# Reordering of three engine streams: expert index loads on the tensor engine, and residual add, input split and projection stages in the Mamba pipeline

A Trainium2 kernel in raw Bass, reviewed for correctness before it was run.

## The reference

~~~python
import numpy as np
import jax
import jax.numpy as jnp
def _softmax(x, axis=-1):
    return jax.nn.softmax(x, axis=axis)
def _gelu(x):
    return jax.nn.gelu(x, approximate=True)
def _silu(x):
    return jax.nn.silu(x)
def _sigmoid(x):
    return jax.nn.sigmoid(x)
def _layernorm(x, axis=-1, eps=1e-05):
    m = jnp.mean(x, axis=axis, keepdims=True)
    v = jnp.var(x, axis=axis, keepdims=True)
    return (x - m) / jnp.sqrt(v + eps)
def _scatter_add(tgt, idx, src, axis=0):
    return tgt.at[idx].add(src)
def _segment_sum(src, seg, n):
    return jax.ops.segment_sum(src, seg, n)
kernel_name = 'mk_prb_d1_jaxref_r4_476f96'
def setup_inputs(seed: int=0):
    np.random.seed(seed)
    _w = jnp.asarray
    def _L0_attn_setup():
        import jax, jax.numpy as jnp
        import numpy as np
        D_MODEL = 512
        D_STATE = 128
        D_CONV = 4
        EXPAND = 2
        HEADDIM = 64
        NGROUPS = 1
        CHUNK = 64
        D_INNER = EXPAND * D_MODEL
        NHEADS = D_INNER // HEADDIM
        HG = NHEADS // NGROUPS
        CONV_DIM = D_INNER + 2 * NGROUPS * D_STATE
        D_IN_PROJ = 2 * D_INNER + 2 * NGROUPS * D_STATE + NHEADS
        BATCH = 2
        SEQLEN = 512
        EPS = 1e-05
        def _mamba2(u, in_proj_w, conv_w, conv_b, dt_bias, A_log, D_skip, norm_w, out_proj_w):
            b, l, _ = u.shape
            nc = l // CHUNK
            zxbcdt = u @ in_proj_w.T
            z = zxbcdt[..., :D_INNER]
            xBC = zxbcdt[..., D_INNER:D_INNER + CONV_DIM]
            dt = jax.nn.softplus(zxbcdt[..., D_INNER + CONV_DIM:] + dt_bias)
            xp = jnp.pad(xBC, ((0, 0), (D_CONV - 1, 0), (0, 0)))
            conv = conv_b + sum((conv_w[:, k] * xp[:, k:k + l, :] for k in range(D_CONV)))
            xBC = jax.nn.silu(conv)
            x = xBC[..., :D_INNER].reshape(b, l, NHEADS, HEADDIM)
            Bm = xBC[..., D_INNER:D_INNER + NGROUPS * D_STATE].reshape(b, l, NGROUPS, D_STATE)
            Cm = xBC[..., D_INNER + NGROUPS * D_STATE:].reshape(b, l, NGROUPS, D_STATE)
            A = -jnp.exp(A_log)
            xc = x.reshape(b, nc, CHUNK, NGROUPS, HG, HEADDIM)
            dtc = dt.reshape(b, nc, CHUNK, NGROUPS, HG)
            Bc = Bm.reshape(b, nc, CHUNK, NGROUPS, D_STATE)
            Cc = Cm.reshape(b, nc, CHUNK, NGROUPS, D_STATE)
            dA = jnp.transpose(dtc * A.reshape(NGROUPS, HG), (0, 3, 4, 1, 2))
            dA_cs = jnp.cumsum(dA, axis=-1)
            seg = dA_cs[..., :, None] - dA_cs[..., None, :]
            tri = jnp.tril(jnp.ones((CHUNK, CHUNK), bool))
            Lmat = jnp.where(tri, jnp.exp(seg), 0.0)
            xdt = xc * dtc[..., None]
            CB = jnp.einsum('bclgn,bcsgn->bcgls', Cc, Bc)
            Y_diag = jnp.einsum('bcgls,bgHcls,bcsgHp->bclgHp', CB, Lmat, xdt)
            decay_states = jnp.exp(dA_cs[..., -1:] - dA_cs)
            states = jnp.einsum('bcsgn,bgHcs,bcsgHp->bcgHpn', Bc, decay_states, xdt)
            chunk_decay = jnp.exp(dA_cs[..., -1])
            def step(carry, inp):
                st, dec = inp
                return (carry * dec[..., None, None] + st, carry)
            _, prev = jax.lax.scan(step, jnp.zeros_like(states[:, 0]), (jnp.moveaxis(states, 1, 0), jnp.moveaxis(chunk_decay, -1, 0)))
            prev = jnp.moveaxis(prev, 0, 1)
            Y_off = jnp.einsum('bclgn,bcgHpn,bgHcl->bclgHp', Cc, prev, jnp.exp(dA_cs))
            y = (Y_diag + Y_off).reshape(b, l, NHEADS, HEADDIM) + x * D_skip[None, None, :, None]
            y = y.reshape(b, l, D_INNER)
            y = y * jax.nn.silu(z)
            yg = y.reshape(b, l, NGROUPS, D_INNER // NGROUPS)
            yg = yg * jax.lax.rsqrt(jnp.mean(yg * yg, axis=-1, keepdims=True) + EPS)
            y = yg.reshape(b, l, D_INNER) * norm_w
            return y @ out_proj_w.T
        ks = jax.random.split(jax.random.key(seed), 8)
        u = jax.random.normal(ks[0], (BATCH, SEQLEN, D_MODEL), jnp.float32)
        in_proj_w = jax.random.normal(ks[1], (D_IN_PROJ, D_MODEL), jnp.float32) * D_MODEL ** (-0.5)
        conv_w = jax.random.normal(ks[2], (CONV_DIM, D_CONV), jnp.float32) * D_CONV ** (-0.5)
        conv_b = jax.random.normal(ks[3], (CONV_DIM,), jnp.float32) * 0.1
        dt = jnp.exp(jax.random.uniform(ks[4], (NHEADS,), jnp.float32) * (np.float32(np.log(0.1)) - np.float32(np.log(0.001))) + np.float32(np.log(0.001)))
        dt = jnp.clip(dt, 0.0001, None)
        dt_bias = dt + jnp.log(-jnp.expm1(-dt))
        A_log = jnp.log(jax.random.uniform(ks[5], (NHEADS,), jnp.float32, minval=1.0, maxval=16.0))
        D_skip = jnp.ones((NHEADS,), jnp.float32)
        norm_w = jnp.ones((D_INNER,), jnp.float32)
        out_proj_w = jax.random.normal(ks[6], (D_MODEL, D_INNER), jnp.float32) * D_INNER ** (-0.5)
        return dict(u=u, in_proj_w=in_proj_w, conv_w=conv_w, conv_b=conv_b, dt_bias=dt_bias, A_log=A_log, D_skip=D_skip, norm_w=norm_w, out_proj_w=out_proj_w)
    _L0_attn_in = _L0_attn_setup()
    def _L0_ffn_setup():
        import jax, jax.numpy as jnp
        import numpy as np
        TOP_K = 2
        def moe_forward(x, w_gate_router, w_gate_proj, w_up_proj, w_down_proj):
            E = w_gate_router.shape[0]
            scores = jnp.einsum('bsd,ed->bse', x, w_gate_router)
            topk_scores, topk_idx = jax.lax.top_k(scores, TOP_K)
            topk_probs = jax.nn.softmax(topk_scores, axis=-1)
            weights = jnp.sum(topk_probs[..., None] * jax.nn.one_hot(topk_idx, E, dtype=x.dtype), axis=-2)
            gate = jnp.einsum('bsd,efd->bsef', x, w_gate_proj)
            up = jnp.einsum('bsd,efd->bsef', x, w_up_proj)
            hidden = jax.nn.silu(gate) * up
            out = jnp.einsum('bsef,edf,bse->bsd', hidden, w_down_proj, weights)
            return out
        key = jax.random.key(seed)
        k1, k2, k3, k4, k5 = jax.random.split(key, 5)
        B, S, D, E, F = (2, 256, 512, 8, 192)
        scale_in = 1.0 / np.sqrt(D)
        scale_ff = 1.0 / np.sqrt(F)
        return {'x': jax.random.normal(k1, (B, S, D), dtype=jnp.float32), 'w_gate_router': jax.random.normal(k2, (E, D), dtype=jnp.float32) * scale_in, 'w_gate_proj': jax.random.normal(k3, (E, F, D), dtype=jnp.float32) * scale_in, 'w_up_proj': jax.random.normal(k4, (E, F, D), dtype=jnp.float32) * scale_in, 'w_down_proj': jax.random.normal(k5, (E, D, F), dtype=jnp.float32) * scale_ff}
    _L0_ffn_in = _L0_ffn_setup()
    _d = {'L0_attn_u': _L0_attn_in['u'], 'L0_attn_in_proj_w': _L0_attn_in['in_proj_w'], 'L0_attn_conv_w': _L0_attn_in['conv_w'], 'L0_attn_conv_b': _L0_attn_in['conv_b'], 'L0_attn_dt_bias': _L0_attn_in['dt_bias'], 'L0_attn_A_log': _L0_attn_in['A_log'], 'L0_attn_D_skip': _L0_attn_in['D_skip'], 'L0_attn_norm_w': _L0_attn_in['norm_w'], 'L0_attn_out_proj_w': _L0_attn_in['out_proj_w'], 'L0_ffn_w_gate_router': _L0_ffn_in['w_gate_router'], 'L0_ffn_w_gate_proj': _L0_ffn_in['w_gate_proj'], 'L0_ffn_w_up_proj': _L0_ffn_in['w_up_proj'], 'L0_ffn_w_down_proj': _L0_ffn_in['w_down_proj']}
    _x0 = _d['L0_attn_u']
    _d['L0_attn_u'] = jax.random.normal(jax.random.fold_in(jax.random.key(seed), 1), (1, 2048, 512), dtype=_x0.dtype)
    del _x0
    return _d
def reference(L0_attn_u, L0_attn_in_proj_w, L0_attn_conv_w, L0_attn_conv_b, L0_attn_dt_bias, L0_attn_A_log, L0_attn_D_skip, L0_attn_norm_w, L0_attn_out_proj_w, L0_ffn_w_gate_router, L0_ffn_w_gate_proj, L0_ffn_w_up_proj, L0_ffn_w_down_proj):
    def _L0_attn_ref(u, in_proj_w, conv_w, conv_b, dt_bias, A_log, D_skip, norm_w, out_proj_w):
        import jax, jax.numpy as jnp
        import numpy as np
        D_MODEL = 512
        D_STATE = 128
        D_CONV = 4
        EXPAND = 2
        HEADDIM = 64
        NGROUPS = 1
        CHUNK = 64
        D_INNER = EXPAND * D_MODEL
        NHEADS = D_INNER // HEADDIM
        HG = NHEADS // NGROUPS
        CONV_DIM = D_INNER + 2 * NGROUPS * D_STATE
        D_IN_PROJ = 2 * D_INNER + 2 * NGROUPS * D_STATE + NHEADS
        BATCH = 2
        SEQLEN = 512
        EPS = 1e-05
        def _mamba2(u, in_proj_w, conv_w, conv_b, dt_bias, A_log, D_skip, norm_w, out_proj_w):
            b, l, _ = u.shape
            nc = l // CHUNK
            zxbcdt = u @ in_proj_w.T
            z = zxbcdt[..., :D_INNER]
            xBC = zxbcdt[..., D_INNER:D_INNER + CONV_DIM]
            dt = jax.nn.softplus(zxbcdt[..., D_INNER + CONV_DIM:] + dt_bias)
            xp = jnp.pad(xBC, ((0, 0), (D_CONV - 1, 0), (0, 0)))
            conv = conv_b + sum((conv_w[:, k] * xp[:, k:k + l, :] for k in range(D_CONV)))
            xBC = jax.nn.silu(conv)
            x = xBC[..., :D_INNER].reshape(b, l, NHEADS, HEADDIM)
            Bm = xBC[..., D_INNER:D_INNER + NGROUPS * D_STATE].reshape(b, l, NGROUPS, D_STATE)
            Cm = xBC[..., D_INNER + NGROUPS * D_STATE:].reshape(b, l, NGROUPS, D_STATE)
            A = -jnp.exp(A_log)
            xc = x.reshape(b, nc, CHUNK, NGROUPS, HG, HEADDIM)
            dtc = dt.reshape(b, nc, CHUNK, NGROUPS, HG)
            Bc = Bm.reshape(b, nc, CHUNK, NGROUPS, D_STATE)
            Cc = Cm.reshape(b, nc, CHUNK, NGROUPS, D_STATE)
            dA = jnp.transpose(dtc * A.reshape(NGROUPS, HG), (0, 3, 4, 1, 2))
            dA_cs = jnp.cumsum(dA, axis=-1)
            seg = dA_cs[..., :, None] - dA_cs[..., None, :]
            tri = jnp.tril(jnp.ones((CHUNK, CHUNK), bool))
            Lmat = jnp.where(tri, jnp.exp(seg), 0.0)
            xdt = xc * dtc[..., None]
            CB = jnp.einsum('bclgn,bcsgn->bcgls', Cc, Bc)
            Y_diag = jnp.einsum('bcgls,bgHcls,bcsgHp->bclgHp', CB, Lmat, xdt)
            decay_states = jnp.exp(dA_cs[..., -1:] - dA_cs)
            states = jnp.einsum('bcsgn,bgHcs,bcsgHp->bcgHpn', Bc, decay_states, xdt)
            chunk_decay = jnp.exp(dA_cs[..., -1])
            def step(carry, inp):
                st, dec = inp
                return (carry * dec[..., None, None] + st, carry)
            _, prev = jax.lax.scan(step, jnp.zeros_like(states[:, 0]), (jnp.moveaxis(states, 1, 0), jnp.moveaxis(chunk_decay, -1, 0)))
            prev = jnp.moveaxis(prev, 0, 1)
            Y_off = jnp.einsum('bclgn,bcgHpn,bgHcl->bclgHp', Cc, prev, jnp.exp(dA_cs))
            y = (Y_diag + Y_off).reshape(b, l, NHEADS, HEADDIM) + x * D_skip[None, None, :, None]
            y = y.reshape(b, l, D_INNER)
            y = y * jax.nn.silu(z)
            yg = y.reshape(b, l, NGROUPS, D_INNER // NGROUPS)
            yg = yg * jax.lax.rsqrt(jnp.mean(yg * yg, axis=-1, keepdims=True) + EPS)
            y = yg.reshape(b, l, D_INNER) * norm_w
            return y @ out_proj_w.T
        return _mamba2(u, in_proj_w, conv_w, conv_b, dt_bias, A_log, D_skip, norm_w, out_proj_w)
    def _L0_ffn_ref(x, w_gate_router, w_gate_proj, w_up_proj, w_down_proj):
        import jax, jax.numpy as jnp
        import numpy as np
        TOP_K = 2
        def moe_forward(x, w_gate_router, w_gate_proj, w_up_proj, w_down_proj):
            E = w_gate_router.shape[0]
            scores = jnp.einsum('bsd,ed->bse', x, w_gate_router)
            topk_scores, topk_idx = jax.lax.top_k(scores, TOP_K)
            topk_probs = jax.nn.softmax(topk_scores, axis=-1)
            weights = jnp.sum(topk_probs[..., None] * jax.nn.one_hot(topk_idx, E, dtype=x.dtype), axis=-2)
            gate = jnp.einsum('bsd,efd->bsef', x, w_gate_proj)
            up = jnp.einsum('bsd,efd->bsef', x, w_up_proj)
            hidden = jax.nn.silu(gate) * up
            out = jnp.einsum('bsef,edf,bse->bsd', hidden, w_down_proj, weights)
            return out
        return moe_forward(x, w_gate_router, w_gate_proj, w_up_proj, w_down_proj)
    x = L0_attn_u
    xn = _layernorm(x, axis=-1)
    x = x + _L0_attn_ref(xn, L0_attn_in_proj_w, L0_attn_conv_w, L0_attn_conv_b, L0_attn_dt_bias, L0_attn_A_log, L0_attn_D_skip, L0_attn_norm_w, L0_attn_out_proj_w) + _L0_ffn_ref(xn, L0_ffn_w_gate_router, L0_ffn_w_gate_proj, L0_ffn_w_up_proj, L0_ffn_w_down_proj)
    return x
_drawn_inputs = setup_inputs
def setup_inputs(seed=0):
    import zlib
    import numpy as np
    out = dict(_drawn_inputs(seed))
    spreads = {'L0_attn_D_skip': (1.0, 0.2), 'L0_attn_norm_w': (1.0, 0.2)}
    factors = {}
    for name, (base, spread) in spreads.items():
        noise = np.random.default_rng([zlib.crc32(name.encode()), seed]).standard_normal(out[name].shape)
        drawn = base * np.exp(spread * noise) if base else spread * noise
        out[name] = jnp.asarray(drawn.astype(out[name].dtype))
    for name, factor in factors.items():
        out[name] = (out[name] * factor).astype(out[name].dtype)
    return out
~~~

## The kernel before

This version passed the check below.

Parts that the change does not touch are left out, as marked.

~~~python
from contextlib import ExitStack
import concourse.bass as bass
from concourse import mybir
ALU = mybir.AluOpType
ACT = mybir.ActivationFunctionType
AX = mybir.AxisListType
F32 = mybir.dt.float32
F32R = mybir.dt.float32r
BF16 = mybir.dt.bfloat16
U32 = mybir.dt.uint32
I32 = mybir.dt.int32
P = 128
TOKENS, D = 2048, 512
KD = D // P
INNER, STATE, HEADS, HD, TAPS = 1024, 128, 16, 64, 4
XB = INNER // P
CB = XB + 2
E, F = 8, 192
FH = F // 2
T = TOKENS // P
G = T // 2
GT = 2 * P
C = HEADS + E
J = 2 * T + E
SIZES = {F32: 4, F32R: 4, BF16: 2, U32: 4, I32: 4}
ROW = {}
for _name, _n in (("rank", E), ("full", T), ("before", E * E), ("tile", J), ("iota", P), ("tok_tile", 2 * T)):
    ROW[_name] = slice(sum(s.stop - s.start for s in ROW.values()), sum(s.stop - s.start for s in ROW.values()) + _n)
ROW_N = max(s.stop for s in ROW.values())
EPS = 1e-5
BIG = 1.0e30
# ... lines 32 to 41 left out
def block(nc, x, w_in, w_dtr, w_out, conv_w, conv_b, dt_bias, a_log, d_skip, norm_w,
          w_gu, w_down, ident_in, tri_in, stri_in, row_in, part_in, out):
    ctx = ExitStack()
    with ctx:
        def sem(name):
            return ctx.enter_context(nc.semaphore(name))
        def dram(name, shape):
            return nc.dram_tensor(name, shape, F32, kind="Internal").ap()
# ... lines 50 to 61 left out
        slot_u = lasting("slot_u", [P, 2, T], U32)
        prob = lasting("prob", [P, 2, T])
        idx = lasting("idx", [P, J], U32)
        eidx = lasting("eidx", [1, J], I32)
# ... lines 66 to 77 left out
        with nc.Block() as engines:
            front_parts = front(nc, Area(nc, lasting.at, top - weights_size), sem, x, w_dtr, dt_bias, a_log,
                                w_gu, w_down, ident_in, tri_in, stri_in, row_in, part_in, xn_d, xt_d, cs_d,
                                ident, tri, cs_tok, dt_tok, slot_u, prob, idx, eidx, guh, gul, dh, dl, odd_stage, front_done)
            expert_parts = experts(nc, Area(nc, lasting.at + PRE * slice_size, top - weights_size), sem, w_in, win_stage, stage_in,
                                   xn_d, y_d, ident, idx, eidx, guh, gul, dh, dl, front_done)
# ... lines 84 to 89 left out
        mamba(nc, Area(nc, lasting.at + (KD - 1) * slice_size, top), lasting.at, win_stage, stage_in, sem, x, w_in, w_out, conv_w, conv_b, d_skip,
              norm_w, xt_d, cs_d, y_d, ident, tri, cs_tok, dt_tok, slot_u, prob, out)
PRE = 2
CR = 1
# ... lines 94 to 108 left out
def static(i, *values):
    return isinstance(i, int) and i in values
def front(nc, area, sem, x, w_dtr_in, dt_bias, a_log, w_gu, w_down, ident_in, tri_in, stri_in, row_in, part_in,
          xn_d, xt_d, cs_d, ident, tri, cs_tok, dt_tok, slot_u, prob, idx, eidx, guh, gul, dh, dl,
          odd_stage, front_done):
    with ExitStack() as ctx:
        sb = area
        def pb(name, shape):
            return ctx.enter_context(nc.psum_tensor(name, shape, F32))
        row = sb("row", [P, ROW_N])
        part = sb("part", [P, 1])
        stri = sb("stri", [P, P])
        stats = [sb(f"stats{i}", [P, 2, 6]) for i in range(2)]
# ... lines 122 to 202 left out
        NQ = T // 2
# ... lines 204 to 206 left out
        def sync(sp):
# ... lines 208 to 214 left out
            sp.dma_start(stri[:, :], stri_in).then_inc(consts_in, 16)
            sp.dma_start(part[:, :], part_in).then_inc(consts_in, 16)
            sp.dma_start(xin[1][:, :, :], xr[1]).then_inc(x_in[1], 16)
            def body(q, par):
# ... lines 219 to 253 left out
        def scalar(act):
            act.wait_ge(consts_in, 16 * 8)
            act.activation(a_bc[:, :], alog_bc[:, :], ACT.Exp).then_inc(a_done, 1)
            def body(q, par, r):
                act.wait_ge(w_in[par], r * 32 + 32)
                act.copy(guh[:, bass.ds(q, 1), :, :].rearrange("p e k n -> p (e k) n"), gur[par][:, :, :]
                         ).then_inc(w_hi, 1)
                act.copy(dh[:, bass.ds(q, 1), :, :].rearrange("p e k n -> p (e k) n"), dr[par][:, :, :]
                         ).then_inc(w_hi, 1)
                if not static(q, 0):
# ... lines 264 to 278 left out
        def vector(dve):
# ... lines 280 to 297 left out
            def projected(q):
                dve.wait_ge(r_done, q + 1 + CR)
                dve.tensor_copy(rt[:, :], pr[:, :]).then_inc(rt_done, 1)
                dve.wait_ge(rtr_done, q + 1)
                dve.tensor_copy(rr[:, bass.ds(q * 2, 2), :], prt[:, :, :]).then_inc(rr_done, 1)
            def body(q, par, r):
                dve.wait_ge(rstd_done, q + 1)
# ... lines 305 to 311 left out
                dve.wait_ge(w_hi, q * 2 + 2)
                dve.tensor_tensor(gul[:, bass.ds(q, 1), :, :].rearrange("p e k n -> p (e k) n"), gur[par][:, :, :],
                                  guh[:, bass.ds(q, 1), :, :].rearrange("p e k n -> p (e k) n").bitcast(F32),
                                  ALU.subtract).then_inc(w_lo, 1)
                dve.tensor_tensor(dl[:, bass.ds(q, 1), :, :].rearrange("p e k n -> p (e k) n"), dr[par][:, :, :],
                                  dh[:, bass.ds(q, 1), :, :].rearrange("p e k n -> p (e k) n").bitcast(F32),
                                  ALU.subtract).then_inc(w_lo, 1)
                if not static(q, 0):
# ... lines 320 to 428 left out
            route.step(dve.tensor_tensor(gt[:, :, 0:E], tiles[:, :].unsqueeze(1).broadcast_to([P, E, E]),
                                         row[:, ROW["before"]].rearrange("p (a b) -> p a b", a=E), ALU.mult))
            time.after()
            time.step(dve.tensor_scalar(prob[:, 0, :], i1[:, :], 0.5, None, ALU.mult))
            route.after()
            route.step(dve.tensor_reduce(base[:, :], gt[:, :, 0:E], AX.X, ALU.add))
            time.after()
            time.step(dve.tensor_tensor(prob[:, 1, :], prob[:, 0, :], m2[:, :], ALU.mult))
            route.after()
            route.step(dve.tensor_tensor(end[:, :], base[:, :], tiles[:, :], ALU.add))
# ... lines 439 to 470 left out
            dve.tensor_tensor(who[:, :, 0:J], in_tile[:, :, :],
                              row[:, ROW["tok_tile"]].unsqueeze(2).broadcast_to([P, n2, J]), ALU.mult)
            dve.tensor_scalar(who[:, :, J:2 * J], in_tile[:, :, :], part[:, 0:1], None, ALU.mult).then_inc(who_done, 1)
            dve.wait_ge(tok_done, 1)
            route.step(dve.tensor_scalar(tokf[:, :], ptok[:, 0:J], float(P), None, ALU.mult))
# ... lines 476 to 532 left out
def experts(nc, area, sem, w_in, win_stage, stage_in, xn_d, y_d, ident, idx, eidx, guh, gul, dh, dl, front_done):
    with ExitStack() as ctx:
        sb = area
        def pb(name, shape):
            return ctx.enter_context(nc.psum_tensor(name, shape, F32))
# ... lines 538 to 578 left out
        def gpsimd(pool):
# ... lines 580 to 582 left out
            def body(j, par, r):
                pool.wait_ge(xtr, j + CR - 1) if not static(j, 0) else None
                pool.tensor_copy(ic[par][:, :], idx[:, bass.ds(j, 1)]).then_inc(ic_done, 1)
                pool.wait_ge(ic_done, j + 1)
                pool.sem_inc(ic_ready, 1)
                pool.indirect_dma_start(xg[par][:, :], None, xn_d,
                                        bass.IndirectOffsetOnAxis(ap=ic[par][:, 0:1], axis=0)).then_inc(xg_in[par], 16)
            by_twos(pool, J, body)
        def scalar(act):
# ... lines 592 to 631 left out
                dve.tensor_tensor(h[:, :], hg[:, :], pg[par][:, F:2 * F], ALU.mult).then_inc(h_done, 1)
                if not static(j, J - 1):
                    low(j + 1, 1 - par)
                dve.wait_ge(h_hi, j + 1)
                dve.tensor_tensor(hl[par][:, :, :], ph[par][:, :, :], hh[par][:, :, :].bitcast(F32),
                                  ALU.subtract).then_inc(h_lo, 1)
            low(0, 0)
            by_twos(dve, J, body)
        def tensor(pe):
            pe.sem_inc(xtr, CR)
            pe.sem_inc(down, CR)
            pe.wait_ge(front_done, 1)
            def turn(j, par, r):
                pe.wait_ge(xg_in[par], r * 16 + 16)
                pe.wait_ge(x_lo, j - 1 + CR) if not static(j, 0) else None
                for k in range(KD):
                    tr = pe.transpose(px[par][:, k, :], xg[par][:, k * P:(k + 1) * P], ident[:, :])
                tr.then_inc(xtr, 1)
            def of(ww, e, k):
                return ww[:, bass.ds(e, 1), k, :].rearrange("p e n -> p (e n)")
            def gate_up(j, par, e):
                pe.wait_ge(x_lo, j + 1 + CR)
                pe.wait_ge(h_done, j + 1)
                n = 0
                for xx, ww in ((xgh, guh), (xgh, gul), (xgl, guh)):
                    for k in range(KD):
                        mm = pe.matmul(pg[par][:, :], xx[par][:, k, :], of(ww, e, k), start=n == 0, stop=n == 11)
                        n += 1
                mm.then_inc(gu, 1)
            def down_product(j, par, e):
                pe.wait_ge(h_lo, j + 3)
                pe.wait_ge(y_done, j - 1 + CR) if not static(j, 0) else None
                n = 0
                for xx, ww in ((hh, dh), (hh, dl), (hl, dh)):
                    for k in range(2):
                        mm = pe.matmul(pd[par][:, :], xx[par][:, k, :], of(ww, e, k), start=n == 0, stop=n == 5)
                        n += 1
                mm.then_inc(down, 1)
            def turn_hidden(j, par):
                pe.wait_ge(h_done, j + 3)
                pe.wait_ge(h_lo, j + 1)
                for k in range(2):
                    tr = pe.transpose(ph[par][:, k, :], h[:, k * FH:(k + 1) * FH], ident[:, :])
                tr.then_inc(htr, 1)
            def expert_of(j):
                return pe.value_load(eidx[0:1, bass.ds(j, 1)], min_val=0, max_val=E - 1)
            def body(j, par, r):
                gate_up(j, par, expert_of(j))
                if not static(j, J - 1):
                    turn(j + 1, 1 - par, r + par)
                if not static(j, 0):
                    down_product(j - 1, 1 - par, expert_of(j - 1))
                turn_hidden(j, par)
            turn(0, 0, 0)
            by_twos(pe, J, body)
            down_product(J - 1, 1, expert_of(J - 1))
        return {"sync": sync, "gpsimd": gpsimd, "scalar": scalar, "vector": vector, "tensor": tensor}
def mamba(nc, area, stage_at, win_stage, stage_in, sem, x, w_in, w_out_in, conv_w_in, conv_b_in, d_skip_in, norm_w_in,
          xt_d, cs_d, y_d, ident, tri, cs_tok, dt_tok, slot_u, prob, out):
    NX, NZ = CB // 2, XB // 2
    PAIRS = ((True, 0), (True, 1), (True, 2), (False, 0), (True, 3), (True, 4), (False, 1), (False, 2), (False, 3))
    NP = len(PAIRS)
    assert NP == NX + NZ
    TAKEN = ((0, 1, 2, 3), (4, 5, 6, 7, 8))
    with ExitStack() as ctx:
        sb = area
        def pb(name, shape):
            return ctx.enter_context(nc.psum_tensor(name, shape, F32))
        wlast = sb("wlast", [P, (CB + XB) * P])
        wraw = [win_stage[:, k, :] for k in range(KD - 1)] + [wlast[:, :]]
        over = Area(nc, stage_at, sb.at)
        m = [over(f"m{i}", [P, HEADS, P]) for i in range(2)]
        xdt = over("xdt", [P, XB, 2, HD])
        xdd = over("xdd", [P, XB, 2, HD])
        y = over("y", [P, XB, P])
        ysq = over("ysq", [P, XB, P])
        xl1 = over("xl1", [P, KD, GT], F32R)
        wh = sb("wh", [P, KD, (CB + XB) * P], F32R)
        wl = sb("wl", [P, KD, (CB + XB) * P], F32R)
        wo = sb("wo", [P, XB, D])
        conv_w = sb("conv_w", [P, CB, TAPS])
        conv_b = sb("conv_b", [P, CB])
        d_skip = sb("d_skip", [P, XB])
        norm_w = sb("norm_w", [P, XB])
        ones = sb("ones", [P, 1])
        nhalf = sb("nhalf1", [P, 1])
        xh = [sb(f"xh{i}", [P, KD, GT], F32R) for i in range(2)]
        xl = [sb("xl0", [P, KD, GT], F32R), xl1]
        HALO = TAPS - 1
        raw = sb("raw", [P, CB, HALO + GT])
        xs = [sb(f"xs{i}", [P, CB, GT]) for i in range(2)]
        zs = [sb(f"zs{i}", [P, XB, GT]) for i in range(2)]
        tx = [sb(f"tx{i}", [P, 2, GT]) for i in range(2)]
        e2 = sb("e2", [P, XB, P])
        cst = [sb(f"cst{i}", [P, HEADS]) for i in range(2)]
        dec = [sb(f"dec{i}", [P, HEADS]) for i in range(2)]
        cd = [sb(f"cd{i}", [P, HEADS]) for i in range(2)]
        btok = sb("btok", [P, P])
        cbm = sb("cbm", [P, P])
        carry = sb("carry", [P, XB, 2, HD])
        var = sb("var", [P, 1])
        rstd = sb("rstdy", [P, 1])
        res = sb("res", [P, D])
        ya = [sb(f"ya{i}", [P, D]) for i in range(2)]
        pwt = sb("pwt", [P, 2])
        sidx = sb("sidx", [P, 2], U32)
        o = sb("o", [P, D])
# ... lines 739 to 753 left out
        e2_in = sem("e2_in")
        res_in = sem("res_in")
        ya_in = [sem(f"ya_in{i}") for i in range(2)]
        sidx_done = sem("sidx_done")
        sidx_ready = sem("sidx_ready")
        pw_done = sem("pw_done")
        ra_done = sem("ra_done")
        in_full = sem("in_full")
        inx_free = sem("inx_free")
# ... lines 763 to 797 left out
        rstd_done = sem("rstd_done_m")
        res_done = sem("res_done")
        o_done = sem("o_done")
        o_out = sem("o_out")
# ... lines 802 to 807 left out
        def _(sp):
# ... lines 809 to 831 left out
            def body(g, par):
                for c in range(2):
                    t = g * 2 + c
                    if not static(t, T - 1):
                        sp.wait_ge(ydiag, t * 2 + CR)
                        load_decays(t + 1, 1 - c)
                    if c == 0 and not static(g, G - 2, G - 1):
                        sp.wait_ge(in_full, g * NP + NP + CR)
                        load_x(g + 2, par)
                    elif c == 0 and static(g, G - 2):
                        sp.wait_ge(in_full, g * NP + NP + CR)
                        sp.sem_inc(xg_in[par], 16)
                    sp.wait_ge(yadd, t + CR)
                    load_decays2(t)
                    if not static(t, 0):
                        store(t - 1)
                    sp.dma_start(res[:, :], x_t[t]).then_inc(res_in, 16)
            body(0, 0)
            body(1, 1)
# ... lines 851 to 858 left out
        def _(pool):
# ... lines 860 to 875 left out
            def body(g, par):
                for c in range(2):
                    t = g * 2 + c
                    first = static(t, 0)
                    pool.wait_ge(xdt_done, t * 2 + 2 + CR)
                    pool.wait_ge(dec_done, t + 1 + CR)
                    pool.wait_ge(st, t + CR)
                    pool.tensor_tensor(xdd[:, :, :, :], xdt[:, :, :, :],
                                       dec[c][:, :].rearrange("p (a b) -> p b a", a=2).unsqueeze(3)
                                       .broadcast_to([P, XB, 2, HD]), ALU.mult).then_inc(xdd_done, 1)
                    if not first:
                        sums(t - 1)
                    if not first:
                        pool.wait_ge(res_done, t + CR)
                    pool.tensor_copy(sidx[:, :], slot_u[:, :, bass.ds(t, 1)].rearrange("p k t -> p (k t)")
                                     ).then_inc(sidx_done, 1)
                    pool.wait_ge(sidx_done, t + 1)
                    pool.sem_inc(sidx_ready, 1)
                    for n in range(2):
                        pool.indirect_dma_start(ya[n][:, :], None, y_d, bass.IndirectOffsetOnAxis(ap=sidx[:, n:n + 1], axis=0)
                                                ).then_inc(ya_in[n], 16)
                    if not first:
                        factor(t - 1)
                    pool.wait_ge(yoff, t * 2 + 2 + CR)
# ... lines 900 to 912 left out
            factor(T - 1)
        def stage_act(act, g, n, par):
            convolved, i = PAIRS[n]
            act.wait_ge(in_full, g * NP + n + 1 + CR)
# ... lines 917 to 929 left out
            convolved, i = PAIRS[n - 1]
            if n and convolved:
                act.wait_ge(ctap, g * (3 * CB) + 6 * i + 6 + CR)
                if i >= 2 or not static(g, 0):
                    act.wait_ge(xs_done, g * NX + i - 1 + CR)
                act.activation(tx[i % 2][:, :, :], xs[par][:, 2 * i:2 * i + 2, :], ACT.Tanh).then_inc(txd, 1)
        def stage_dve(dve, g, n, par):
# ... lines 937 to 952 left out
            convolved, i = PAIRS[n - 1]
            if n and convolved:
                dve.wait_ge(txd, g * NX + i + 1)
                xx = xs[par][:, 2 * i:2 * i + 2, :]
                dve.scalar_tensor_tensor(out=xx, in0=tx[i % 2][:, :, :], scalar=1.0, in1=xx, op0=ALU.add,
                                         op1=ALU.mult).then_inc(xs_done, 1)
        def split_act(act, g, par, r):
            act.wait_ge(xg_in[par], r * 16 + 16)
            act.copy(xh[par][:, :, :], xl[par][:, :, :].bitcast(F32)).then_inc(xh_done, 1)
        def split_dve(dve, g, par):
            dve.wait_ge(xh_done, g + 1)
            dve.tensor_tensor(xl[par][:, :, :], xl[par][:, :, :].bitcast(F32), xh[par][:, :, :].bitcast(F32),
# ... lines 965 to 983 left out
        def _(act):
            for s in (inx_free, btok_done, dec_done, me, e2_done, ysqd):
                act.sem_inc(s, CR)
            for k in range(KD):
                act.wait_ge(stage_in, 16 * PRE) if k < PRE else act.wait_ge(w_in_s[k - PRE], 16)
                act.copy(wh[:, k, :], wraw[k]).then_inc(w_hi, 1)
            split_act(act, 0, 0, 0)
            act.wait_ge(prep, 4)
            def decay_factors(t, c):
                act.wait_ge(dsub, t + 1)
                if not static(t, 0):
                    act.wait_ge(cdec, t - 1 + CR)
                act.activation(dec[c][:, :], dec[c][:, :], ACT.Exp)
                act.activation(cd[c][:, :], m[c][:, :, P - 1], ACT.Exp).then_inc(dec_done, 1)
                act.wait_ge(dec_done, t + 1 + CR)
            def kernel_part(t, c, part, parts):
                for h in range(HEADS * part // parts, HEADS * (part + 1) // parts):
                    act.activation(m[c][:, h, :], m[c][:, h, :], ACT.Relu, bias=cst[c][:, h:h + 1],
                                   scale=-1.0).then_inc(seg, 1)
                if part == parts - 1:
                    act.wait_ge(seg, t * HEADS + HEADS)
                    act.activation(m[c][:, :, :], m[c][:, :, :], ACT.Exp, scale=-1.0).then_inc(me, 1)
            def square(t):
                act.wait_ge(ygate, t + 1 + CR)
                act.wait_ge(ss, t + CR)
                act.activation(ysq[:, :, :], y[:, :, :], ACT.Square).then_inc(ysqd, 1)
            for n in range(NP):
                stage_act(act, 0, n, 0)
                if n == 3:
                    split_act(act, 1, 1, 0)
                    decay_factors(0, 0)
                if n > 3:
                    kernel_part(0, 0, n - 4, NP - 4)
            def body(g, par, r):
                for c in range(2):
                    t = g * 2 + c
                    taken = TAKEN[c] if not static(g, G - 1) else ()
                    more = not static(t, T - 1)
                    act.wait_ge(btr, t + 1)
                    act.wait_ge(st, t + CR)
                    act.copy(btok[:, :], pk[:, 0, :]).then_inc(btok_done, 1)
                    for n in taken[:1]:
                        stage_act(act, g + 1, n, 1 - par)
                    act.wait_ge(e2_in, t * 32 + 32)
                    act.activation(e2[:, :, :], e2[:, :, :], ACT.Exp).then_inc(e2_done, 1)
                    if more:
                        decay_factors(t + 1, 1 - c)
                        kernel_part(t + 1, 1 - c, 0, 4)
                    if not static(t, 0):
                        square(t - 1)
                    for part in range(1, 4):
                        for n in taken[part:part + 1]:
                            stage_act(act, g + 1, n, 1 - par)
                        if more:
                            kernel_part(t + 1, 1 - c, part, 4)
                    if c == 1 and taken:
                        split_act(act, g + 2, par, r + 1)
                    for n in taken[4:]:
                        stage_act(act, g + 1, n, 1 - par)
            by_twos(act, G, body)
            square(T - 1)
        @block.vector
        def _(dve):
            for s in (inz_free, xs_done, xdt_done, cbm_done, m_done, ye, yd, cadd, var_done, o_done, ctap, res_done):
                dve.sem_inc(s, CR)
            dve.sem_inc(o_out, 16)
            dve.memset(ones[:, :], 1.0).then_inc(prep, 1)
            dve.memset(carry[:, :, :, :], 0.0).then_inc(prep, 1)
            for k in range(KD):
                dve.wait_ge(w_hi, k + 1)
                dve.tensor_tensor(wl[:, k, :], wraw[k], wh[:, k, :].bitcast(F32), ALU.subtract).then_inc(w_lo, 1)
            split_dve(dve, 0, 0)
            dve.memset(raw[:, :, GT:GT + HALO], 0.0).then_inc(prep, 1)
            dve.wait_ge(c_in, 80)
            dve.tensor_scalar(conv_w[:, :, :], conv_w[:, :, :], 0.5, None, ALU.mult)
            dve.tensor_scalar(conv_b[:, :], conv_b[:, :], 0.5, None, ALU.mult).then_inc(prep, 1)
            def decay_differences(t, g, c):
                dve.wait_ge(bc_in[c], g * 16 + 16)
                if not static(t, 0):
                    dve.wait_ge(me, t - 1 + CR)
                    dve.wait_ge(xdd_done, t - 1 + CR)
                dve.tensor_copy(cst[c][:, :], cs_tok[:, bass.ds(t, 1), :].rearrange("p t h -> p (t h)")
                                ).then_inc(cst_done, 1)
                dve.wait_ge(cst_done, t + 1)
                dve.tensor_tensor(dec[c][:, :], m[c][:, :, P - 1], cst[c][:, :], ALU.subtract).then_inc(dsub, 1)
            for n in range(NP):
                stage_dve(dve, 0, n, 0)
                if n == 1:
                    decay_differences(0, 0, 0)
                if n == 4:
                    split_dve(dve, 1, 1)
            for b in range(XB):
                ins = dve.tensor_scalar(wo[:, b, :], wo[:, b, :], norm_w[:, b:b + 1], 0.5, ALU.mult, ALU.mult)
            ins.then_inc(prep, 1)
            def body(g, par):
                for c in range(2):
                    t = g * 2 + c
                    tok = slice(c * P, (c + 1) * P)
                    first = static(t, 0)
                    taken = TAKEN[c] if not static(g, G - 1) else ()
                    def decayed(half):
                        blocks = slice(4 * half, 4 * half + 4)
                        dve.wait_ge(yoff, t * 2 + half + 1 + CR)
                        dve.wait_ge(e2_done, t + 1 + CR)
                        dve.tensor_tensor(e2[:, blocks, :], py[0][:, :, :], e2[:, blocks, :], ALU.mult).then_inc(ye, 1)
                    def own(half):
                        dve.wait_ge(ydiag, t * 2 + half + 1 + CR)
                        if half == 0:
                            dve.wait_ge(op, t + CR)
                            dve.wait_ge(ysqd, t + CR)
                        for b in range(4 * half, 4 * half + 4):
                            ins = dve.scalar_tensor_tensor(
                                out=y[:, b, :], in0=xs[par][:, b, tok], scalar=d_skip[:, b:b + 1],
                                in1=py[1][:, b - 4 * half, :], op0=ALU.mult, op1=ALU.add)
                        ins.then_inc(yd, 1)
                    dve.wait_ge(ydiag, t * 2 + CR)
                    for half in range(2):
                        dve.wait_ge(xtr, t * 2 + half + 1)
                        dve.tensor_tensor(
                            xdt[:, 4 * half:4 * half + 4, :, :],
                            pxb[half][:, :, :].rearrange("p b (a d) -> p b a d", a=2),
                            dt_tok[:, bass.ds(t, 1), :].rearrange("p t (a b) -> p (t b) a", a=2)
                            [:, 4 * half:4 * half + 4, :].unsqueeze(3).broadcast_to([P, 4, 2, HD]),
                            ALU.mult).then_inc(xdt_done, 1)
                    dve.wait_ge(cbt, t + 1)
                    dve.tensor_tensor(cbm[:, :], pk[:, 1, :], tri[:, :], ALU.mult).then_inc(cbm_done, 1)
                    dve.wait_ge(me, t + 1 + CR)
                    dve.wait_ge(cbm_done, t + 1 + CR)
                    dve.tensor_tensor(m[c][:, :, :], m[c][:, :, :],
                                      cbm[:, :].unsqueeze(1).broadcast_to([P, HEADS, P]), ALU.mult).then_inc(m_done, 1)
                    if not static(t, T - 1):
                        decay_differences(t + 1, g + c, 1 - c)
                    for n in taken[:2]:
                        stage_dve(dve, g + 1, n, 1 - par)
                    if not first:
                        variance(t - 1)
                    decayed(0)
                    if not first:
                        finish(t - 1)
                    decayed(1)
                    own(0)
                    for n in taken[2:3]:
                        stage_dve(dve, g + 1, n, 1 - par)
                    own(1)
                    dve.wait_ge(cdec, t + 1 + CR)
                    for half in range(2):
                        dve.wait_ge(st, t + 1 + CR)
                        sl = carry[:, 4 * half:4 * half + 4, :, :].rearrange("p b a d -> p (b a d)")
                        dve.tensor_tensor(sl, pxb[half][:, :, :].rearrange("p b l -> p (b l)"), sl,
                                          ALU.add).then_inc(cadd, 1)
                    for n in taken[3:4]:
                        stage_dve(dve, g + 1, n, 1 - par)
                    dve.wait_ge(res_done, t + CR)
                    dve.tensor_copy(pwt[:, :], prob[:, :, bass.ds(t, 1)].rearrange("p k t -> p (k t)")
                                    ).then_inc(pw_done, 1)
                    dve.wait_ge(pw_done, t + 1)
                    dve.wait_ge(res_in, t * 16 + 16)
                    dve.wait_ge(ya_in[0], t * 16 + 16)
                    dve.scalar_tensor_tensor(out=res[:, :], in0=ya[0][:, :], scalar=pwt[:, 0:1], in1=res[:, :],
                                             op0=ALU.mult, op1=ALU.add).then_inc(ra_done, 1)
                    dve.wait_ge(ra_done, t + 1)
                    dve.wait_ge(ya_in[1], t * 16 + 16)
                    dve.scalar_tensor_tensor(out=res[:, :], in0=ya[1][:, :], scalar=pwt[:, 1:2], in1=res[:, :],
                                             op0=ALU.mult, op1=ALU.add).then_inc(res_done, 1)
                    if c == 1 and taken:
                        split_dve(dve, g + 2, par)
                    for n in taken[4:]:
                        stage_dve(dve, g + 1, n, 1 - par)
            def variance(t):
                dve.wait_ge(ss, t + 1 + CR)
                dve.tensor_scalar(var[:, :], pk[:, 2, 0:1], 0.25 / INNER, EPS, ALU.mult, ALU.add).then_inc(var_done, 1)
            def finish(t):
                dve.wait_ge(rstd_done, t + 1 + CR)
                dve.wait_ge(op, t + 1 + CR)
                dve.wait_ge(res_done, t + 1 + CR)
                dve.wait_ge(o_out, t * 16 + 16)
                dve.scalar_tensor_tensor(out=o[:, :], in0=po[:, :], scalar=rstd[:, 0:1], in1=res[:, :],
                                         op0=ALU.mult, op1=ALU.add).then_inc(o_done, 1)
            groups(dve, body)
            variance(T - 1)
            finish(T - 1)
        @block.tensor
        def _(pe):
            for s in (in_full, st, yoff, ydiag, op, ss):
                pe.sem_inc(s, CR)
            pe.wait_ge(w_lo, KD)
            for n in range(NP):
                stage_pe(pe, 0, n, 0)
            pe.wait_ge(prep, 5)
            def project(t):
                pe.wait_ge(ygate, t + 1 + CR)
                pe.wait_ge(o_done, t + CR)
                for b in range(XB):
                    mm = pe.matmul(po[:, :], y[:, b, :], wo[:, b, :], start=b == 0, stop=b == XB - 1)
                mm.then_inc(op, 1)
                pe.wait_ge(tree, t * 3 + 6)
                if not static(t, T - 1):
                    pe.wait_ge(cbm_done, t + 2 + CR)
                pe.matmul(pk[:, 2, 0:1], ysq[:, 0, :], ones[:, :], start=True, stop=True).then_inc(ss, 1)
            def body(g, par):
                for c in range(2):
                    t = g * 2 + c
                    tok = slice(c * P, (c + 1) * P)
                    taken = TAKEN[c] if not static(g, G - 1) else ()
                    def stage(n):
                        for k in taken[n:n + 1]:
                            stage_pe(pe, g + 1, k, 1 - par)
                    def off(half):
                        pe.wait_ge(ye, t * 2 + half + CR)
                        for b in range(4):
                            cols = carry[:, 4 * half + b, :, :].rearrange("p a d -> p (a d)")
                            mm = pe.matmul(py[0][:, b, :], cols, xs[par][:, XB + 1, tok], start=True, stop=True)
                        mm.then_inc(yoff, 1)
                    def diag(half):
                        pe.wait_ge(yd, t * 2 + half + CR)
                        for b in range(4):
                            for a in range(2):
                                mm = pe.matmul(py[1][a * HD:(a + 1) * HD, b, :], xdt[:, 4 * half + b, a, :],
                                               m[c][:, a * XB + 4 * half + b, :], start=True, stop=True)
                        mm.then_inc(ydiag, 1)
                    pe.wait_ge(xs_done, g * NX + NX + CR)
                    if not static(t, 0, 1):
                        pe.wait_ge(var_done, t - 1 + CR)
                    pe.wait_ge(cbm_done, t + CR)
                    pe.transpose(pk[:, 0, :], xs[par][:, XB, tok], ident[:, :]).then_inc(btr, 1)
                    pe.wait_ge(cadd, t * 2 + CR)
                    for half in range(2):
                        for b in range(4):
                            tr = pe.transpose(pxb[half][:, b, :], xs[par][:, 4 * half + b, tok], ident[:, :])
                        tr.then_inc(xtr, 1)
                    pe.wait_ge(btok_done, t + 1 + CR)
                    pe.matmul(pk[:, 1, :], xs[par][:, XB, tok], xs[par][:, XB + 1, tok], start=True,
                              stop=True).then_inc(cbt, 1)
                    stage(0)
                    stage(1)
                    if not static(t, 0):
                        project(t - 1)
                    off(0)
                    stage(2)
                    off(1)
                    pe.wait_ge(m_done, t + 1 + CR)
                    diag(0)
                    pe.wait_ge(xdd_done, t + 1 + CR)
                    for half in range(2):
                        mm = pe.matmul(pxb[half][:, :, :].rearrange("p b l -> p (b l)"), btok[:, :],
                                       xdd[:, 4 * half:4 * half + 4, :, :].rearrange("p b a d -> p (b a d)"),
                                       start=True, stop=True)
                    mm.then_inc(st, 1)
                    diag(1)
                    stage(3)
                    stage(4)
            groups(pe, body)
            project(T - 1)
def kernel(**inputs):
    import numpy as np
    import concourse.bacc as bacc
    from concourse.bass_utils import run_bass_kernel_spmd as run
    a = {k: np.ascontiguousarray(v) for k, v in inputs.items()}
    w = a["L0_attn_in_proj_w"]
    zw, xw, dtw = w[:INNER], w[INNER:INNER + CB * P], w[INNER + CB * P:]
    def by_half(v):
        return v.reshape(XB, 2, -1).transpose(1, 0, 2).reshape(v.shape)
    def rows(wt, n):
        return np.ascontiguousarray(wt.reshape(n, P, -1).transpose(1, 0, 2))
    row = np.zeros((1, ROW_N), np.float32)
    row[0, ROW["rank"]] = np.arange(E, 0, -1)
    row[0, ROW["full"]] = np.arange(T) * P
    row[0, ROW["before"]] = np.tril(np.ones((E, E)), -1).reshape(-1)
    row[0, ROW["tile"]] = np.arange(J)
    row[0, ROW["iota"]] = np.arange(P)
    row[0, ROW["tok_tile"]] = np.tile(np.arange(T), 2)
    gu = np.concatenate([a["L0_ffn_w_gate_proj"], a["L0_ffn_w_up_proj"]], axis=1)
    arrays = {
        "x": a["L0_attn_u"].reshape(TOKENS, D),
        "w_in": rows(np.concatenate([xw, zw]).T, KD),
        "w_dtr": rows(np.concatenate([by_half(dtw), a["L0_ffn_w_gate_router"]]).T, KD),
        "w_out": rows(a["L0_attn_out_proj_w"].T, XB),
        "conv_w": rows(a["L0_attn_conv_w"], CB),
        "conv_b": np.ascontiguousarray(a["L0_attn_conv_b"].reshape(CB, P).T),
        "dt_bias": by_half(a["L0_attn_dt_bias"]).reshape(1, HEADS),
        "a_log": by_half(a["L0_attn_A_log"]).reshape(1, HEADS),
# ... lines 1265 to 1276 left out
    args = [nc.dram_tensor(f"in_{n}", v.shape, F32, kind="ExternalInput").ap() for n, v in arrays.items()]
    args.append(nc.dram_tensor("out", (TOKENS, D), F32, kind="ExternalOutput").ap())
# ... lines 1279 to 1282 left out
~~~

## The change

The change takes waiting out of the engine streams without altering the arithmetic. In the expert loop, the tensor engine reads the expert numbers before the transposes, so that the register loads are finished when the weight addresses are needed. In the Mamba loop, the gathered expert rows are added to the residual one tile later, when the gathers have had time to land. The split of the next input group moves earlier, and projection stages are interleaved differently on ScalarE and TensorE to fill gaps.

~~~diff
--- before.py
+++ after.py
@@ -675,15 +675,21 @@
                 tr.then_inc(htr, 1)
             def expert_of(j):
                 return pe.value_load(eidx[0:1, bass.ds(j, 1)], min_val=0, max_val=E - 1)
             def body(j, par, r):
-                gate_up(j, par, expert_of(j))
+                if not static(j, 0):
+                    before = expert_of(j - 1)
                 if not static(j, J - 1):
+                    following = expert_of(j + 1)
                     turn(j + 1, 1 - par, r + par)
                 if not static(j, 0):
-                    down_product(j - 1, 1 - par, expert_of(j - 1))
+                    down_product(j - 1, 1 - par, before)
                 turn_hidden(j, par)
+                if not static(j, J - 1):
+                    gate_up(j + 1, 1 - par, following)
+            first = expert_of(0)
             turn(0, 0, 0)
+            gate_up(0, 0, first)
             by_twos(pe, J, body)
             down_product(J - 1, 1, expert_of(J - 1))
         return {"sync": sync, "gpsimd": gpsimd, "scalar": scalar, "vector": vector, "tensor": tensor}
 def mamba(nc, area, stage_at, win_stage, stage_in, sem, x, w_in, w_out_in, conv_w_in, conv_b_in, d_skip_in, norm_w_in,
@@ -1030,16 +1036,20 @@
                         decay_factors(t + 1, 1 - c)
                         kernel_part(t + 1, 1 - c, 0, 4)
                     if not static(t, 0):
                         square(t - 1)
-                    for part in range(1, 4):
-                        for n in taken[part:part + 1]:
-                            stage_act(act, g + 1, n, 1 - par)
-                        if more:
-                            kernel_part(t + 1, 1 - c, part, 4)
+                    for n in taken[1:2]:
+                        stage_act(act, g + 1, n, 1 - par)
+                    if more:
+                        kernel_part(t + 1, 1 - c, 1, 4)
+                        kernel_part(t + 1, 1 - c, 2, 4)
+                    for n in taken[2:3]:
+                        stage_act(act, g + 1, n, 1 - par)
+                    if more:
+                        kernel_part(t + 1, 1 - c, 3, 4)
                     if c == 1 and taken:
                         split_act(act, g + 2, par, r + 1)
-                    for n in taken[4:]:
+                    for n in taken[3:]:
                         stage_act(act, g + 1, n, 1 - par)
             by_twos(act, G, body)
             square(T - 1)
         @block.vector
@@ -1112,8 +1122,10 @@
                     dve.tensor_tensor(m[c][:, :, :], m[c][:, :, :],
                                       cbm[:, :].unsqueeze(1).broadcast_to([P, HEADS, P]), ALU.mult).then_inc(m_done, 1)
                     if not static(t, T - 1):
                         decay_differences(t + 1, g + c, 1 - c)
+                    if not first:
+                        residual(t - 1)
                     for n in taken[:2]:
                         stage_dve(dve, g + 1, n, 1 - par)
                     if not first:
                         variance(t - 1)
@@ -1123,8 +1135,10 @@
                     decayed(1)
                     own(0)
                     for n in taken[2:3]:
                         stage_dve(dve, g + 1, n, 1 - par)
+                    if c == 1 and taken:
+                        split_dve(dve, g + 2, par)
                     own(1)
                     dve.wait_ge(cdec, t + 1 + CR)
                     for half in range(2):
                         dve.wait_ge(st, t + 1 + CR)
@@ -1132,24 +1146,24 @@
                         dve.tensor_tensor(sl, pxb[half][:, :, :].rearrange("p b l -> p (b l)"), sl,
                                           ALU.add).then_inc(cadd, 1)
                     for n in taken[3:4]:
                         stage_dve(dve, g + 1, n, 1 - par)
-                    dve.wait_ge(res_done, t + CR)
-                    dve.tensor_copy(pwt[:, :], prob[:, :, bass.ds(t, 1)].rearrange("p k t -> p (k t)")
-                                    ).then_inc(pw_done, 1)
-                    dve.wait_ge(pw_done, t + 1)
-                    dve.wait_ge(res_in, t * 16 + 16)
-                    dve.wait_ge(ya_in[0], t * 16 + 16)
-                    dve.scalar_tensor_tensor(out=res[:, :], in0=ya[0][:, :], scalar=pwt[:, 0:1], in1=res[:, :],
-                                             op0=ALU.mult, op1=ALU.add).then_inc(ra_done, 1)
-                    dve.wait_ge(ra_done, t + 1)
-                    dve.wait_ge(ya_in[1], t * 16 + 16)
-                    dve.scalar_tensor_tensor(out=res[:, :], in0=ya[1][:, :], scalar=pwt[:, 1:2], in1=res[:, :],
-                                             op0=ALU.mult, op1=ALU.add).then_inc(res_done, 1)
-                    if c == 1 and taken:
-                        split_dve(dve, g + 2, par)
                     for n in taken[4:]:
                         stage_dve(dve, g + 1, n, 1 - par)
+            def residual(t):
+                if not static(t, 0):
+                    dve.wait_ge(res_done, t + CR)
+                dve.tensor_copy(pwt[:, :], prob[:, :, bass.ds(t, 1)].rearrange("p k t -> p (k t)")
+                                ).then_inc(pw_done, 1)
+                dve.wait_ge(pw_done, t + 1)
+                dve.wait_ge(res_in, t * 16 + 16)
+                dve.wait_ge(ya_in[0], t * 16 + 16)
+                dve.scalar_tensor_tensor(out=res[:, :], in0=ya[0][:, :], scalar=pwt[:, 0:1], in1=res[:, :],
+                                         op0=ALU.mult, op1=ALU.add).then_inc(ra_done, 1)
+                dve.wait_ge(ra_done, t + 1)
+                dve.wait_ge(ya_in[1], t * 16 + 16)
+                dve.scalar_tensor_tensor(out=res[:, :], in0=ya[1][:, :], scalar=pwt[:, 1:2], in1=res[:, :],
+                                         op0=ALU.mult, op1=ALU.add).then_inc(res_done, 1)
             def variance(t):
                 dve.wait_ge(ss, t + 1 + CR)
                 dve.tensor_scalar(var[:, :], pk[:, 2, 0:1], 0.25 / INNER, EPS, ALU.mult, ALU.add).then_inc(var_done, 1)
             def finish(t):
@@ -1159,8 +1173,9 @@
                 dve.wait_ge(o_out, t * 16 + 16)
                 dve.scalar_tensor_tensor(out=o[:, :], in0=po[:, :], scalar=rstd[:, 0:1], in1=res[:, :],
                                          op0=ALU.mult, op1=ALU.add).then_inc(o_done, 1)
             groups(dve, body)
+            residual(T - 1)
             variance(T - 1)
             finish(T - 1)
         @block.tensor
         def _(pe):
@@ -1210,12 +1225,12 @@
                     for half in range(2):
                         for b in range(4):
                             tr = pe.transpose(pxb[half][:, b, :], xs[par][:, 4 * half + b, tok], ident[:, :])
                         tr.then_inc(xtr, 1)
+                    stage(0)
                     pe.wait_ge(btok_done, t + 1 + CR)
                     pe.matmul(pk[:, 1, :], xs[par][:, XB, tok], xs[par][:, XB + 1, tok], start=True,
                               stop=True).then_inc(cbt, 1)
-                    stage(0)
                     stage(1)
                     if not static(t, 0):
                         project(t - 1)
                     off(0)
~~~

## The check

The check is the build for the chip, then a run in the instruction-level simulator with its race detector on. The run must end, and the outputs must be finite and agree with the reference within bounds. The ways it can end:

A. it passes
B. a data race: two accesses to the same memory (SBUF, PSUM or DRAM) that nothing orders, a PSUM bank conflict among them
C. a semaphore race: a wait that different increments can meet, or an increment or clear that is not ordered with a wait and can change what the wait sees
D. deadlock or hang: instructions wait on each other for ever, whether the build finds the cycle, the simulator stops, or the run times out
E. NaN or inf turns up in an output or on the way
F. wrong values: finite, but they differ from the reference by more than the check allows
G. a read of memory that was never written or still holds another tile's data, or an access out of bounds
H. the build refuses the kernel: no space, an operand or instruction that the hardware rules do not allow, or a check of the builder such as low-precision accumulation
I. the chip stops the program with an error

## The review, before the run

**Experts, TensorE.** Written out, the old order is turn(0), gate_up(0), turn(1), hidden(0), gate_up(1), turn(2), down(0), hidden(1), gate_up(2). The new prologue plus `gate_up(j + 1, 1 - par, following)` at the end of each body gives the same sequence.
- Parities and thresholds match: gate_up(j+1) still waits `x_lo >= j+2+CR` and `h_done >= j+2`. PSUM reuse of `pg`, `px`, `ph` and `pd` is therefore unchanged.
- Only the `value_load`s move. `before` is j-1 and `following` is j+1, guarded at 0 and J-1, so the index stays in 0..39.
- Two loaded values are now live together, where one sufficed before. The number of loads is unchanged.
- `expert_of(0)` now runs before turn(0)'s `xg_in` wait, so of the waits shown only `pe.wait_ge(front_done, 1)` orders it after the writing of `eidx`. The producer is not shown. A semaphore with that name should cover it.

**Residual.** `residual(t-1)` now runs in DVE trip t, before `finish(t-1)`.
- `finish(t-1)` waits `res_done >= t+CR`, which is exactly the count after t residuals plus the credit.
- `res`: the load for t follows `store(t-1)`. Since `finish(t)` incs `o_done`, that store must follow finish(t-1), and finish follows residual(t-1). No overwrite while live.
- `ya` and `sidx`: Pool trip t waits `res_done >= t+CR`, so residual(t-1) has finished with both gathers before they are reissued.
- `pwt`: the copy waits for the previous residual. Only t=0 skips that wait, and it has no predecessor.
- Cycle check: Pool's wait now needs DVE trip t up to residual(t-1). Before that point DVE needs ydiag(t-1), xtr(t), cbt(t), me(t), `bc_in` for t+1 and `xdd_done >= t+CR`, which is xdd(t-1). None of these lies behind Pool's wait in trip t. Pool issues xdd(t) and sums(t-1) before waiting. factor(t-1) needs variance(t-1), which comes after residual(t-1).
- residual(t-1) needs `res_in` and `ya_in` of t-1, both issued in trip t-1.
- Tail: `residual(T - 1)` precedes the last variance and finish. Its gather waits for residual(T-2), inside DVE trip T-1.

**Split.** `split_dve(g+2)` waits `xh_done >= g+3`.
- ACT reaches `split_act` after stages 4, 5, 6 and all kernel parts. DVE has done stages 4, 5, 6 by then. Stage 6's tanh tail on ACT needs `ctap` from DVE stage 5, already issued.
- ACT stages 7 and 8 now follow the split on ACT, matching DVE. Had ACT kept stage 7 before its split, that would still need only PE stage(3), not DVE's own(1).
- `xl[par]` is free: the load waited for all of group g in `in_full`, and running stages use `xl[1 - par]`.

**ACT stages.** Slices [:1], [1:2], [2:3], [3:] cover each tuple once, and kernel parts 0..3 each run once. At c=0, stage 3 moves behind kernel part 3; that needs only `seg`, so no circle. Its i=2 tail needs DVE stage 2, which is earlier. Stage 3 remains after square(t-1), which has waited for `ygate`.

**TensorE stage(0).** It moves ahead of the `btok_done` wait but stays after `pe.wait_ge(cadd, t * 2 + CR)`, so reuse of `xs[1 - par]` is still behind own(1) of t-1. For n=4 the previous convolved stage is n=2, which ACT drains in trip t-1. For n=0 the previous stage is n=8, from trip t-1 or, at t=0, from the prologue. Neither needs cbt(t). Stage_pe's body is hidden; the names imply separate projection banks from `pk`.

**Other points.** No shape, dtype or numeric change, and the operations on each buffer are the same. `prob[..., ds(t-1,1)]` starts at 0 in the second tile.

Least trusted place: the first expert load, resting on `front_done`.

A 0.87, B 0.04, C 0.01, D 0.04, E 0.005, F 0.01, G 0.01, H 0.01, I 0.005

Forecast: A.

## The result

The version passed the check.

## Which parts matter

Each of these was run through the same check:

- the change without its part at lines 679 to 686 (from `gate_up(j, par, expert_of(j))`) of the kernel before: passed the check
- the change without its part at lines 1034 to 1041 (from `for part in range(1, 4):`) of the kernel before: passed the check

## Why

The change moves work inside in-order engine streams. It holds because each moved piece stays on the right side of the waits that already guarded it.

**Residual one trip later.** `residual(t - 1)` now runs in DVE trip t, after `decay_differences(t + 1, g + c, 1 - c)` and before `finish(t - 1)`.
- After residuals 0 to t-1, `res_done` holds t+CR. That is what `finish(t - 1)` asks for, and also what Pool trip t asks for with `pool.wait_ge(res_done, t + CR)`.
- In Pool trip t the order is xdd(t), `sums(t - 1)`, that wait, the gathers, `factor(t - 1)`. In its trip t before residual(t-1), DVE waits directly on Pool for `xdd_done` up to xdd(t-1) and for the gathers issued in Pool trip t-1; what earlier DVE trips needed lies in earlier Pool trips. Nothing it needs lies behind the wait.
- `ya` and `sidx` are reused only after that wait. Residual(t-1) has by then waited for both `ya_in` semaphores, so both gathers have landed and been read.
- `res` still dies in `finish`. Only its middle use moved.

Two slips would have hung it (not run). With residual(t-1) placed after `finish(t - 1)`, DVE would wait in finish for a `res_done` increment that comes later in its own stream. Without the tail `residual(T - 1)`, `res_done` would stop at T-1+CR while `finish(T - 1)` waits for T+CR.

The moved function kept `dve.wait_ge(pw_done, t + 1)` and `dve.wait_ge(ra_done, t + 1)`. The Trainium skill's page "VectorE: DVE Perf Modes" says program order alone does not make one Vector instruction's result safe for the next to read, so these waits matter.

**Split.** `split_dve(dve, g + 2, par)` now precedes `own(1)` and waits for `xh_done` of g+3. ACT reaches its matching `split_act` after stages 4, 5 and 6, and DVE has issued its own 4, 5 and 6 by then. In the old ACT order, stage 7 also comes before the split. Stage 7 needs TensorE's `stage(3)`, which follows `diag(1)`. The one wait inside `diag(1)` is for the first `yd` of trip t, from `own(0)`, and DVE issues that before the split. The run without the ACT part passed, so the new DVE order works with either ACT order.

**ACT stages.** The slices `[:1]`, `[1:2]`, `[2:3]` and `[3:]` take each stage once, and kernel parts 0 to 3 each run once. In trip c=0, stage 3 now follows part 3. Its tail needs DVE stage 2, which waits for nothing later on ACT.

**Experts.** Flattened, both versions issue turn(0), gate_up(0), turn(1), hidden(0), gate_up(1), turn(2), down(0), hidden(1). All thresholds and parities therefore stand. Only the `value_load` calls moved, and `following` and `before` are loaded and used in the same body call. The first load now comes before the first `xg_in` wait and has `pe.wait_ge(front_done, 1)` ahead of it. The whole version passed, and so did the run without this part, so the part is not needed for passing and does no harm in this check.

**TensorE `stage(0)`.** It passes the `btok_done` wait but stays after `pe.wait_ge(cadd, t * 2 + CR)`. DVE issues the carry adds of t-1 after `own(1)` of t-1, which in a c=0 trip is the last `own` to read the `xs` half that the coming stages refill. ACT copies `btok` before it reaches its own first stage, so that copy does not need TensorE's `stage(0)`; the waits inside `stage_pe` are not shown.

**Not settled.** The residual, split and `stage(0)` moves were not run apart. The bodies of `stage_pe`, `sums`, `factor` and `store` are left out, so their share rests on the version before passing and on this pass. No timing is shown.

## On a chip

No run on a chip is shown, so neither the result there nor any gain in time is known. The Trainium skill's page "SBUF — State Buffer" says a Vector instruction with two SBUF inputs and a GpSimd instruction that reads SBUF contend for a shared port, and the one that starts second is blocked until the first finishes. The moved residual's adds are of that Vector kind, so where they now fall against Pool's work could change the speed either way.

## The review in hindsight

The forecast was right. The deciding step was the cycle check on the residual: "Pool issues xdd(t) and sums(t-1) before waiting." It put Pool's `res_done` wait in code order and showed that DVE needs nothing from behind it before residual(t-1).

The flattened expert sequence closed the other large hunk, since equal order on TensorE carries every old wait over unchanged. The remark that ACT could have kept stage 7 before its split, needing "only PE stage(3), not DVE's own(1)", was borne out by the run with the old ACT order.

The place it trusted least, the first expert load behind `front_done`, gave no trouble. Its doubt was reasonable, since the writer of `eidx` lies in lines left out.

## What to carry to other kernels

When a step is delayed by one trip of a pipelined loop, recount its semaphore for every waiter on every engine, and list what each waiter does before and after its wait. Check that the step still comes ahead of its consumer in its own engine's stream and that the last trip has its tail call. When a loop body is rotated, write out both flattened sequences: if they are equal, waits included, the order on that engine is unchanged, and what did move, such as register loads, still has to be checked against the waits now ahead of it and the index at the first and last trip.
